# Style-modulated convolutions followed by a top-four mixture-of-experts feed-forward layer

A Trainium2 kernel in raw Bass, and a series of changes to it. Each change is traced through the code, then its result is given.

The kernel first walks over G groups of 128 rows: Tensor runs four convolution layers as split high and low passes, Scalar and Vector evacuate, modulate and split the results, and Sync moves rows in and out. Vector also picks four experts per row, and Pool scatters row ids and weights into the DRAM tensor `lists`. In the second phase each job covers 256 rows of one expert: Pool gathers rows of `h_rows` through the ids in `gid`, Tensor, Scalar and Vector compute the gated feed-forward, and Pool adds `yb` into `out` through the ids in `sid`. Every engine has its own instruction stream, and hand-counted semaphores such as `gather_id`, `b_gathered0`, `scatter_id` and `b_added0` order the work between them and within Pool.

## The inputs

The reference program's inputs, by name, type and shape:

~~~text
x: float32 [128, 32, 512]
cond_512: float32 [128, 64]
L0_cond_weights: float32 [4, 32, 32, 3]
L0_cond_biases: float32 [4, 32]
L0_cond_mod_w: float32 [4, 32, 64]
L0_cond_mod_b: float32 [4, 32]
L0_ffn_gate_w: float32 [16, 512]
L0_ffn_bias: float32 [16]
L0_ffn_Wg: float32 [16, 256, 512]
L0_ffn_Wu: float32 [16, 256, 512]
L0_ffn_Wd: float32 [16, 512, 256]
L0_ffn_Sg: float32 [256, 512]
L0_ffn_Su: float32 [256, 512]
L0_ffn_Sd: float32 [512, 256]
~~~

## The kernel

This version passes the check below. Parts that the changes do not touch are left out, as marked.

~~~python
from contextlib import ExitStack
import concourse.bass as bass
from concourse import mybir
P = 128
F32 = mybir.dt.float32
F32R = mybir.dt.float32r
BF16 = mybir.dt.bfloat16
I32 = mybir.dt.int32
U32 = mybir.dt.uint32
ALU = mybir.AluOpType
ACT = mybir.ActivationFunctionType
AX_X = mybir.AxisListType.X
def mk_adaln_ffn(nc, x, styleT, cw, cb, modT, mod_b, gateT, ebias, Wup, Wdn, Sup, Sdn, out):
    B, C, L = x.shape
    NL, _, _, K = cw.shape
    SD = styleT.shape[0]
    E, _, HC, I2 = Wup.shape
    I, H = I2 // 2, HC * P
    TOPK = 4
    T = B * C
    G = T // P
    NB = P // C
    IC = I // P
    JOB = 2 * P
    MAXJOBS = T // JOB
    assert 2 * MAXJOBS == T // P
    COLS = T // P
    PAD = 2 * P
    TAPS = (3, 6, 3, 6)
    TAP0 = (0, 3, 9, 12)
    NT = sum(TAPS)
    UP, SAME, DOWN, SQ = K, K + 1, K + 3, K + 6
    NM = K + 6
    Q = P // C
    W = 2 * L // Q
    SCALE = 1.0 / float(C * K * K) ** 0.5
    assert L == 512 and H == L and C * NB == P and 2 * I == 512 and NL == 4 and K == 3
    JOBS = TOPK * T // JOB + E
    BK = (1 / 8, 3 / 8, 3 / 8, 1 / 8)
    UPK = tuple(2 * b for b in BK)
    R = 4
    ROUNDS = G // R - 1
    LAST = R * ROUNDS
    assert G % R == 0 and R % 2 == 0
    x_rows = x.rearrange("b c l -> (b c) l")
    h_rows = nc.dram_tensor("h_rows", [T + PAD, H], F32, kind="Internal").ap()
    lists = nc.dram_tensor("lists", [P * E * COLS, 2], F32, kind="Internal").ap()
    with ExitStack() as ctx:
        def sb(name, shape, dt=F32):
            return ctx.enter_context(nc.sbuf_tensor(name, shape, dt))
        def sem(name):
            return ctx.enter_context(nc.semaphore(name))
        bank = [ctx.enter_context(nc.psum_tensor(f"bank{i}", [P, 512], F32)) for i in range(8)]
# ... lines 54 to 60 left out
        tok = sb("tok", [P, R])
        tok_i = sb("tok_i", [P, R], I32)
        pad_i = sb("pad_i", [P, 2], I32)
        wnat = sb("wnat", [P, NL, C, K])
        mats = sb("mats", [P, NT + 4, C])
# ... lines 66 to 107 left out
        zt = [sb("zt_hi", [P, 2, IC, P], F32R), sb("zt_lo", [P, 2, IC, P], F32R)]
        logit = sb("logit", [P, R, E])
        sig = sb("sig", [P, R, E])
        sc = sb("sc", [P, R, E])
        top = sb("top", [P, R, 8])
        topi = sb("topi", [P, R, 8], U32)
        topf = sb("topf", [P, R, TOPK])
        tsum = sb("tsum", [P, R])
        tsum2 = sb("tsum2", [P, R])
        trec = sb("trec", [P, R])
        hot = sb("hot", [P, R, TOPK, E])
        mask = sb("mask", [P, R + 1, E], BF16)
        msum = sb("msum", [P, E], BF16)
        pos = sb("pos", [P, R, E])
        hotpos = sb("hotpos", [P, R, TOPK, E])
        key = sb("key", [P, R, TOPK])
        key_i = sb("key_i", [P, R, TOPK], I32)
        lane_i = sb("lane_i", [P, R, TOPK], I32)
        col_i = sb("col_i", [P, R, TOPK], I32)
        place = sb("place", [P, 3, R, TOPK], I32)
        entry = sb("entry", [P, 3, R, TOPK, 2])
        cnt = sb("cnt", [P, E])
        over = sb("over", [P, E, E])
        njobs = sb("njobs", [P, E])
        before = sb("before", [P, E + 1, E])
        iota_b = sb("iota_b", [P, E + 1], I32)
        iota_bf = sb("iota_bf", [P, E + 1])
        spread = sb("spread", [P, 4, E + 1, E])
        job0 = sb("job0", [P, E + 1])
        rank = sb("rank", [P, E + 1])
        found = sb("found", [P, E + 1, E])
        order = sb("order", [P, E + 1])
        first = sb("first", [P, E + 1])
        beyond = sb("beyond", [P, E + 1])
        table = sb("table", [P, E + 1, 5], I32)
        ahalf = sb("ahalf", [P, E // 2])
        pairs = sb("pairs", [P, 1])
        meta = sb("meta", [P, 3], I32)
        all_ids = sb("all_ids", [P, E * COLS], I32)
        gid = sb("gid", [P, 2], I32)
        sid = sb("sid", [P, 2], I32)
        sid_next = sb("sid_next", [P, 2], I32)
        xg = sb("xg", [P, 2, H])
        yb = sb("yb", [P, 2, H])
        names = ("style_loaded taps_loaded bias_loaded gate_loaded iota_done consts_done dve_step taps_ready mats_ready wsqt_ready "
                 "s_psum diag_t wts_hi wts_lo dem_psum sqrt_done s_ready scales_ready "
                 "raw_loaded w_hi w_lo fill_written "
                 "x_loaded0 x_loaded1 base_loaded0 base_loaded1 x0_hi x0_lo "
                 "l0_done l1_done l2_done l3_done t1_ready t2_ready t3_ready h_ready "
                 "x1_ready x1_stacked x2_ready x3_ready xt_t xt_hi xt_lo up_done sg_ready z_ready "
                 "logits_done sig_ready mask_ready prefix_done place_ready zt_t zt_hi zt_lo down_done "
                 "o_ready h_written0 h_written1 o_written0 o_written1 scattered scattered0 scattered1 "
                 "lists_loaded count_done table_ready ids_ready logit_ready "
                 "gather_id b_gathered0 b_gathered1 b_xt_t b_xt_hi b_xt_lo b_gate b_up b_sg b_z b_zt_hi b_zt_lo "
                 "b_down b_y scatter_id b_added0 b_added1 landed_pool landed_act landed_dve landed_pe landed_sp").split()
        S = {n: sem(n) for n in names}
        LANDS = {nc.gpsimd.engine: "pool", nc.scalar.engine: "act", nc.vector.engine: "dve", nc.tensor.engine: "pe"}
        def land(eng):
            eng.sem_inc(S[f"landed_{LANDS[eng.engine]}"], 1)
        def hi_passes(pe, dst, terms):
            for n, (lhs, rhs, data_moves) in enumerate(terms):
                for a in range(2):
                    r = pe.matmul(dst, lhs[a if data_moves else 0], rhs[0 if data_moves else a],
                                  start=n == 0 and a == 0, stop=False)
            return r
        def lo_passes(pe, dst, terms, last=True):
            for n, (lhs, rhs, data_moves) in enumerate(terms):
                r = pe.matmul(dst, lhs[0 if data_moves else 1], rhs[1 if data_moves else 0],
                              start=False, stop=last and n == len(terms) - 1)
            return r
        def in_lists(value, least, most):
            return nc.s_assert_within(value, least, most, skip_runtime_bounds_check_because=
                                      "an expert has at most MAXJOBS jobs, so its columns are its own in the lists")
        def routed(eng, first_job, other_jobs):
            eng.wait_ge(S["table_ready"], 1)
            turns = eng.value_load(meta[0:1, 0:1], min_val=1, max_val=E // 2)
            experts = eng.value_load(meta[0:1, 1:2], min_val=1, max_val=E)
            with eng.Fori(0, turns) as p:
                first = eng.value_load(table[0:1, bass.ds(p * 2, 1), 2], min_val=0, max_val=JOBS)
                for u in range(2):
                    i = p * 2 + u
                    def one():
                        at = first_job(i, first, 1 - u)
                        end = eng.value_load(table[0:1, bass.ds(i, 1), 3], min_val=1, max_val=JOBS)
                        with eng.If(first + 1 < end):
                            other_jobs(first, end, at, 1 - u)
                        land(eng)
                        return end
                    if u == 0:
                        first = one()
                    else:
                        with eng.If(i < experts):
                            one()
        MATRICES = ((0, 0, K), (1, SAME, 2), (2, DOWN, 3), (None, UP, 1))
# ... lines 202 to 215 left out
        def of_matrices(src, at, m):
            return big[:, at:at + m].rearrange("p t q c -> p (t q c)") if src is None else bank[src][:, 0:m * P]
        def scored(g, u):
            if isinstance(g, int):
                return 1 if g > LAST else R if g >= R and g % R == 0 else 0
            return R if u == 0 else 0
        block = ctx.enter_context(nc.Block())
        @block.sync
        def _(sp):
# ... lines 225 to 237 left out
            sp.dma_start(h_rows[T:T + P, :], zrow[:]).then_inc(S["fill_written"], 16)
            sp.dma_start(lists.rearrange("(p n) w -> p n w", p=P), all_lists[:]).then_inc(S["fill_written"], 16)
            def stack(g):
                sp.wait_ge(S["x1_ready"], g * 2 + 2)
                if not (isinstance(g, int) and g == 0):
                    sp.wait_ge(S["l1_done"], g * 2)
                for q, (plane, src, dst) in enumerate(((1, 0, 1), (0, 0, 0), (1, 0, 0), (0, 1, 0))):
                    n = W - src - dst
                    for b in range(NB):
                        sp.dma_start(x1[C * q:C * q + C, :, b, dst:dst + n].bitcast(F32),
                                     x1p[C * b:C * b + C, :, plane, src:src + n].bitcast(F32)).then_inc(S["x1_stacked"], 16)
# ... lines 249 to 252 left out
            def body(g, par, k, head=False, tail=0):
                if tail < 2:
                    if tail < 1 or g < G - 1:
                        stack(g + 1)
                    if tail < 1 and not (isinstance(g, int) and g == G - 3):
                        sp.wait_ge(S["x0_hi"], g + 2)
                        sp.wait_ge(S["x0_lo"], g + 2)
                        sp.dma_start(xraw[:, 1 - par, :], x_rows[bass.ds(P * (g + 3), P), :]).then_inc(S[f"x_loaded{1 - par}"], 16)
                if not head:
                    sp.wait_ge(S["o_ready"], g)
                    sp.dma_start(out[bass.ds(P * (g - 1), P), :], orow[:, 1 - par, :]).then_inc(S[f"o_written{1 - par}"], 16)
                    if tail < 1:
                        sp.dma_start(xbase[:, 1 - par, :], x_rows[bass.ds(P * (g + 1), P), :]).then_inc(S[f"base_loaded{1 - par}"], 16)
                if tail < 2:
                    sp.wait_ge(S["h_ready"], g + 1)
                    for q in range(Q):
                        sp.dma_start(h_rows[bass.ds(P * g, P), q * (L // Q):(q + 1) * (L // Q)].rearrange("(b c) w -> c b w", b=NB),
                                     hrow[C * q:C * q + C, par]).then_inc(S[f"h_written{par}"], 16)
            def load_expert(number):
                sp.dma_start(wraw[:], Wup[bass.ds(number, 1)].rearrange("a p c i -> p (a c) i")).then_inc(S["raw_loaded"], 16)
                sp.dma_start(wdraw[:], Wdn[bass.ds(number, 1)].rearrange("a p c h -> p (a c) h")).then_inc(S["raw_loaded"], 16)
            body(0, 0, 0, head=True)
            body(1, 1, None)
            body(2, 0, None)
            sp.wait_ge(S["w_lo"], HC + IC)
            load_expert(0)
            with sp.Fori(1, (G - 4) // 2) as it:
                for u in range(2):
                    body(it * 2 + (1 + u), (1 + u) % 2, None)
            body(G - 3, 1, None)
            body(G - 2, 0, None, tail=1)
            sp.dma_start(xbase[:, 1, :], x_rows[P * (G - 1):P * G, :]).then_inc(S["base_loaded1"], 16)
            body(G - 1, 1, None, tail=1)
            body(G, 0, None, tail=2)
            sp.wait_ge(S["scattered"], 16 * TOPK * R * ROUNDS + 16)
            for par in range(2):
                sp.wait_ge(S[f"scattered{par}"], 16 * TOPK * (R // 2))
            sp.dma_start(all_lists[:], lists.rearrange("(p n) w -> p n w", p=P)).then_inc(S["lists_loaded"], 16)
            sp.wait_ge(S["table_ready"], 1)
            experts = sp.value_load(meta[0:1, 1:2], min_val=1, max_val=E)
            with sp.Fori(0, experts) as i:
                sp.wait_ge(S["w_lo"], (i + 2) * (HC + IC))
                load_expert(sp.value_load(table[0:1, bass.ds(i + 1, 1), 0], min_val=0, max_val=E - 1))
            sp.wait_ge(S["raw_loaded"], (experts + 2) * 32)
            sp.sem_inc(S["landed_sp"], 1)
        @block.gpsimd
        def _(pool):
            pool.iota(iota_ei[:], pattern=[[1, E]], base=0, channel_multiplier=0).then_inc(S["iota_done"], 1)
            pool.iota(iota_b[:], pattern=[[1, E + 1]], base=0, channel_multiplier=0).then_inc(S["iota_done"], 1)
            pool.iota(tok_i[:], pattern=[[P, R]], base=0, channel_multiplier=1).then_inc(S["iota_done"], 1)
            pool.iota(pad_i[:], pattern=[[P, 2]], base=T, channel_multiplier=1).then_inc(S["iota_done"], 1)
            pool.memset(ident[:], 0.0).then_inc(S["iota_done"], 1)
            pool.memset(tri[:], 1.0).then_inc(S["iota_done"], 1)
            pool.memset(ones[:], 1.0).then_inc(S["iota_done"], 1)
            pool.wait_ge(S["iota_done"], 7)
            pool.affine_select(out=ident[:], in_=ident[:], compare_op=ALU.not_equal, fill=1.0, base=0,
                               pattern=[[-1, P]], channel_multiplier=1).then_inc(S["iota_done"], 1)
            pool.affine_select(out=tri[:], in_=tri[:], compare_op=ALU.is_gt, fill=0.0, base=0,
                               pattern=[[1, P]], channel_multiplier=-1).then_inc(S["iota_done"], 1)
            pool.wait_ge(S["fill_written"], 16 * 2)
            pool.dma_start(h_rows[T + P:T + 2 * P, :], zrow[:]).then_inc(S["scattered"], 16)
            assert PAD // P == 2
            for n in range(PAD // P):
                pool.dma_start(out[T + P * n:T + P * n + P, :], zrow[:]).then_inc(S[f"b_added{n}"], 16)
            def scatter(home, r, done):
                land(pool)
                for k in range(TOPK):
                    pool.indirect_dma_start(
                        out=lists, out_offset=bass.IndirectOffsetOnAxis(ap=place[:, home, r, k:k + 1], axis=0),
                        in_=entry[:, home, r, k, :], in_offset=None).then_inc(S[done], 16)
            with pool.Fori(0, ROUNDS - 1) as it:
                pool.wait_ge(S["place_ready"], it + 1)
                for r in range(R):
                    if r:
                        pool.wait_ge(S["x2_ready" if r == 2 else "x3_ready"], it * (4 * R) + 4 * (R + 2 + r // 2) + 4)
                    scatter(2, r, "scattered")
            pool.wait_ge(S["place_ready"], ROUNDS)
            scatter(2, 0, "scattered")
            for r in range(R):
                if r:
                    pool.wait_ge(S["x3_ready"], (LAST + r) * 4 + 4)
                    scatter(2, r, "scattered")
                pool.wait_ge(S["place_ready"], ROUNDS + r + 1)
                scatter(r % 2, 0, f"scattered{r % 2}")
            pool.wait_ge(S["table_ready"], 1)
            pool.wait_ge(S["ids_ready"], 1)
            pool.wait_ge(S["h_written0"], 16 * Q * (G // 2))
            pool.wait_ge(S["h_written1"], 16 * Q * (G // 2))
            def column(i):
                return pool.value_load(table[0:1, bass.ds(i, 1), 1], min_val=0, max_val=(E - 1) * COLS)
            def gather(u):
                pool.indirect_dma_start(out=xg[:, u, :], out_offset=None, in_=h_rows,
                                        in_offset=bass.IndirectOffsetOnAxis(ap=gid[:, u:u + 1], axis=0)).then_inc(S[f"b_gathered{u}"], 16)
            pool.tensor_copy(gid[:], all_ids[:, 0:2]).then_inc(S["gather_id"], 1)
            pool.wait_ge(S["gather_id"], 1)
            for u in range(2):
                gather(u)
            pool.wait_ge(S["o_written0"], 16 * (G // 2))
            pool.wait_ge(S["o_written1"], 16 * (G // 2))
            def add(u):
                pool.indirect_dma_start(out=out, out_offset=bass.IndirectOffsetOnAxis(ap=sid[:, u:u + 1], axis=0),
                                        in_=yb[:, u, :], in_offset=None, compute_op=ALU.add).then_inc(S[f"b_added{u}"], 16)
            def add_last(j):
                pool.wait_ge(S["b_added0"], 16 * (j + 1))
                pool.wait_ge(S["b_added1"], 16 * (j + 1))
                pool.wait_ge(S["scatter_id"], j * 2 + 1)
                land(pool)
                pool.tensor_copy(sid[:], sid_next[:]).then_inc(S["scatter_id"], 1)
                for u in range(2):
                    pool.wait_ge(S["scatter_id"], j * 2 + 2)
                    pool.wait_ge(S["b_y"], j * 2 + (1 + u))
                    land(pool)
                    add(u)
            def job(j, here, ahead):
                for u in range(2):
                    pool.wait_ge(S[f"b_gathered{u}"], 16 * (j + 1))
                land(pool)
                pool.tensor_copy(gid[:], all_ids[:, bass.ds(ahead, 2)]).then_inc(S["gather_id"], 1)
                for u in range(2):
                    pool.wait_ge(S["gather_id"], j + 2)
                    pool.wait_ge(S["b_xt_t"], j * 2 + (1 + u))
                    land(pool)
                    gather(u)
                add_last(j)
                pool.tensor_copy(sid_next[:], all_ids[:, bass.ds(here, 2)]).then_inc(S["scatter_id"], 1)
            pool.tensor_copy(sid_next[:], pad_i[:]).then_inc(S["scatter_id"], 1)
            experts = pool.value_load(meta[0:1, 1:2], min_val=1, max_val=E)
            with pool.Fori(0, experts) as i:
                here, ahead = column(i), column(i + 1)
                first = pool.value_load(table[0:1, bass.ds(i, 1), 2], min_val=0, max_val=JOBS)
                last = pool.value_load(table[0:1, bass.ds(i, 1), 4], min_val=0, max_val=JOBS - 1)
                with pool.If(first < last):
                    with pool.Fori(first, last) as j:
                        at = in_lists((j - first) * 2 + here, 0, E * COLS - 4)
                        job(j, at, at + 2)
                job(last, in_lists((last - first) * 2 + here, 0, E * COLS - 2), ahead)
            jobs = pool.value_load(meta[0:1, 2:3], min_val=1, max_val=JOBS)
            add_last(jobs)
            pool.wait_ge(S["b_added0"], 16 * (jobs + 2))
            pool.wait_ge(S["b_added1"], 16 * (jobs + 2))
            pool.wait_ge(S["b_gathered0"], 16 * (jobs + 1))
            pool.wait_ge(S["b_gathered1"], 16 * (jobs + 1))
        @block.scalar
        def _(act):
            def weights_hi(n, b, c):
                dst = wup[b][0][:, c, :] if c < HC else wdn[b][0][:, c - HC, :]
                raw = wraw[:, c, :] if c < HC else wdraw[:, c - HC, :]
                if c == 0:
                    act.wait_ge(S["raw_loaded"], n * 32 + 32)
                act.activation(dst, raw, ACT.Copy).then_inc(S["w_hi"], 1)
            for q in range(Q):
                act.dma_start(modb[C * q:C * q + C, :], mod_b.rearrange("l c -> c l"), allow_slow_non_contiguous=True).then_inc(S["bias_loaded"], 16)
                act.dma_start(cbias[C * q:C * q + C, :], cb.rearrange("l c -> c l"), allow_slow_non_contiguous=True).then_inc(S["bias_loaded"], 16)
            act.dma_start(biasrow[:], ebias.rearrange("(a e) -> a e", a=1).broadcast_to([P, E])).then_inc(S["bias_loaded"], 16)
            act.wait_ge(S["taps_ready"], 1)
            matrices(act, range(Q // 2, Q), lambda dst, src: act.activation(dst, src, ACT.Copy)).then_inc(S["mats_ready"], 1)
            for n, (src, at, m) in enumerate(MATRICES):
                act.wait_ge(S["diag_t"], n + 1) if src is not None else act.wait_ge(S["mats_ready"], 2)
                act.activation(cwt[0][:, at:at + m, :].rearrange("p t m -> p (t m)"), of_matrices(src, at, m),
                               ACT.Copy).then_inc(S["wts_hi"], 1)
            def first_in(g, par, k):
                act.wait_ge(S[f"x_loaded{par}"], 16 * (k + 1))
                land(act)
                act.activation(x0[0][:, 1:L + 1], xraw[:, par, :], ACT.Copy, scale=own[:, 0, bass.ds(g, 1)]).then_inc(S["x0_hi"], 1)
            def evac(g, samples, src, dst, l, done):
                for n, b in enumerate(samples):
                    r = act.activation(dst[:, n], src[:, n], ACT.Identity, scale=cA[:, l, bass.ds(g * NB + b, 1)],
                                       bias=cB[:, l, bass.ds(g * NB + b, 1)])
                r.then_inc(done, 1)
            def layer0(g):
                act.wait_ge(S["l0_done"], g + 1)
                if not (isinstance(g, int) and g == 0):
                    act.wait_ge(S["x1_ready"], g * 2)
                land(act)
                act.activation(t1[:], bank[0][:].rearrange("p (w two) -> p two w", two=2), ACT.Identity,
                               scale=own[:, 1, bass.ds(g, 1)], bias=own[:, 2, bass.ds(g, 1)]).then_inc(S["t1_ready"], 1)
            def body(g, u, par, k, tail=0):
                early = isinstance(g, int)
# ... lines 431 to 437 left out
                if tail < 2:
                    for ph in range(2):
                        act.wait_ge(S["l1_done"], g * 2 + (ph + 1))
                        if stage:
                            act.wait_ge(S["x2_ready"], g * 4 - 2 + 2 * ph)
                        land(act)
                        evac(g, (2 * ph, 2 * ph + 1), bank[1 + ph][:].rearrange("p (b w) -> p b w", b=2),
                             t2[:, 2 * ph:2 * ph + 2, :], 1, S["t2_ready"])
# ... lines 446 to 453 left out
                for ph in range(2):
# ... lines 455 to 457 left out
                    if tail < 2:
                        act.wait_ge(S["l2_done"], g * 2 + (ph + 1))
                        if stage:
                            act.wait_ge(S["x3_ready"], g * 4 - 2 + 2 * ph)
                        land(act)
                        evac(g, (2 * ph, 2 * ph + 1), bank[3 + ph][:].rearrange("p (b w) -> p b w", b=2),
                             t3[:, 2 * ph:2 * ph + 2, :], 2, S["t3_ready"])
# ... lines 465 to 497 left out
            def turned_in(j, u):
                act.wait_ge(S["b_xt_t"], j * 2 + (u + 1))
                act.activation(xt[0][:, u].rearrange("p c t -> p (c t)"), bank[4 + u][:], ACT.Copy).then_inc(S["b_xt_hi"], 1)
            for u in range(2):
                turned_in(0, u)
            def job(j, ahead, b):
                def w(*chunks):
                    for c in chunks if ahead is not None else ():
                        weights_hi(ahead, 1 - b, c)
                def gate(c):
                    act.wait_ge(S["b_gate"], j * 2 + (c + 1))
                    act.activation(sg[:, c, :], bank[2 * c][:, 0:JOB], ACT.Sigmoid).then_inc(S["b_sg"], 1)
                def z_in(c):
                    act.wait_ge(S["b_z"], j * 2 + (c + 1))
                    act.activation(zt[0][:, :, c, :], z[:, c, :].rearrange("p (u t) -> p u t", u=2), ACT.Copy).then_inc(S["b_zt_hi"], 1)
                gate(0)
                w(0)
                z_in(0)
                w(1)
                gate(1)
                w(2)
                z_in(1)
                for u in range(2):
                    turned_in(j + 1, u)
                w(3, 4, 5)
            def first_job(i, first, b):
                job(first, i + 2, b)
            def other_jobs(first, end, at, b):
                with act.Fori(first + 1, end) as j:
                    job(j, None, b)
            routed(act, first_job, other_jobs)
        @block.vector
        def _(dve):
            count = [0]
            def link(ins):
                ins.then_inc(S["dve_step"], 1)
                count[0] += 1
                dve.wait_ge(S["dve_step"], count[0])
# ... lines 536 to 558 left out
            def owns(n, a):
                for b in range(NB):
                    rows = slice(C * b, C * b + C)
                    r = dve.tensor_copy(own[rows, n, :], a[rows, 0, :].rearrange("p (g b) -> p g b", b=NB)[:, :, b])
                return r
# ... lines 564 to 600 left out
            def first_in(g, par, k):
                dve.wait_ge(S["x0_hi"], g + 1)
                dve.scalar_tensor_tensor(out=x0[1][:, 1:L + 1], in0=xraw[:, par, :], scalar=own[:, 0, bass.ds(g, 1)],
                                         in1=x0[0][:, 1:L + 1].bitcast(F32), op0=ALU.mult, op1=ALU.subtract).then_inc(S["x0_lo"], 1)
            first_in(0, 0, None)
            dve.wait_ge(S["sqrt_done"], 1)
            def inverse(l):
                return dve.reciprocal(d[:, l:l + 2].rearrange("p l g -> p (l g)"), dv[:, l:l + 2].rearrange("p l g -> p (l g)"))
# ... lines 609 to 628 left out
            def weights_lo(n, b, c):
                dst = wup[b][1][:, c, :] if c < HC else wdn[b][1][:, c - HC, :]
                hi = wup[b][0][:, c, :] if c < HC else wdn[b][0][:, c - HC, :]
                raw = wraw[:, c, :] if c < HC else wdraw[:, c - HC, :]
                dve.wait_ge(S["w_hi"], n * (HC + IC) + (c + 1))
                dve.tensor_tensor(dst, raw, hi.bitcast(F32), ALU.subtract).then_inc(S["w_lo"], 1)
            base = [count[0], 0, None]
            def step(ins):
                base[1] += 1
                ins.then_inc(S["dve_step"], 1)
                dve.wait_ge(S["dve_step"], base[0] + base[1] if base[2] is None else base[2] + base[1])
            def minus(lo, src, hi):
                return dve.tensor_tensor(lo, src, hi.bitcast(F32), ALU.subtract)
            def layer0(g):
                dve.wait_ge(S["t1_ready"], g + 1)
                if not (isinstance(g, int) and g == 0):
                    dve.wait_ge(S["x1_stacked"], g * (16 * Q * NB))
                dve.tensor_copy(x1p[:, 0], t1[:]).then_inc(S["x1_ready"], 1)
                dve.wait_ge(S["x1_ready"], g * 2 + 1)
                minus(x1p[:, 1], t1[:], x1p[:, 0]).then_inc(S["x1_ready"], 1)
            across = lambda a, n: a.rearrange("p r (a e) -> p r a e", a=1).broadcast_to([P, a.shape[1], n, a.shape[2]])
            every = lambda a, n: a.rearrange("p (a e) -> p a e", a=1).broadcast_to([P, n, a.shape[1]])
            def choose(number, many):
                dve.wait_ge(S["sig_ready"], number)
                step(dve.tensor_tensor(sc[:, 0:many], sig[:, 0:many], every(biasrow[:], many), ALU.add))
                land(dve)
                for r in range(many):
                    ins = dve.max(top[:, r], sc[:, r])
                step(ins)
                dve.reduce_sum(tsum[:, 0:many], top[:, 0:many, 0:TOPK], AX_X)
                for r in range(many):
                    ins = dve.max_index(topi[:, r], top[:, r], sc[:, r])
                step(ins)
            def mark(home, scatters, many):
                step(dve.tensor_copy(topf[:, 0:many], topi[:, 0:many, 0:TOPK]))
                dve.tensor_scalar(tsum2[:, 0:many], tsum[:, 0:many], 1e-20, None, ALU.add)
# ... lines 665 to 674 left out
                dve.tensor_scalar(tok[:], tok[:], float(P * many), None, ALU.add)
            def settle(number, home, many):
                dve.wait_ge(S["prefix_done"], number)
                with nc.allow_low_precision(reason="counts up to the number of groups"):
                    if many == R:
# ... lines 680 to 690 left out
                land(dve)
                dve.tensor_tensor(place[:, home, 0:many], lane_i[:, 0:many], col_i[:, 0:many], ALU.add).then_inc(S["place_ready"], 1)
            def body(g, it, u, par, k, tail=0):
                early = isinstance(g, int)
                stage = tail < 3 and not (early and g == 0)
# ... lines 696 to 707 left out
                if tail < 2:
                    for ph in range(2):
# ... lines 710 to 712 left out
                        step(dve.tensor_tensor(ends, ends, edge[:, bass.ds(g * NB + 2 * ph, 2), :], ALU.add))
                        dve.tensor_copy(x2[0][:, two, 0:W], t2[:, two, :]).then_inc(S["x2_ready"], 1)
                        dve.wait_ge(S["x2_ready"], g * 4 + (2 * ph + 1))
                        minus(x2[1][:, two, 0:W], t2[:, two, :], x2[0][:, two, 0:W]).then_inc(S["x2_ready"], 1)
                if stage:
                    dve.wait_ge(S["sg_ready"], g)
                    step(dve.tensor_tensor(z[:, 0, :], sg[:, 0, :], bank[6][:, 0:I], ALU.mult))
                    dve.tensor_tensor(z[:, 0, :], z[:, 0, :], bank[6][:, I:2 * I], ALU.mult).then_inc(S["z_ready"], 1)
                for ph in range(2):
# ... lines 722 to 725 left out
                    if tail < 2:
# ... lines 727 to 737 left out
                        if ph == 1:
                            dve.tensor_copy(x3[0][half, 1, :, 0], t3f[half])
                        dve.tensor_copy(planes[0], turned).then_inc(S["x3_ready"], 1)
                        dve.wait_ge(S["x3_ready"], g * 4 + (2 * ph + 1))
                        if ph == 1:
                            minus(x3[1][half, 1, :, 0], t3f[half], x3[0][half, 1, :, 0])
                        minus(planes[1], turned, planes[0]).then_inc(S["x3_ready"], 1)
                if stage:
                    dve.wait_ge(S["logits_done"], g)
# ... lines 747 to 762 left out
                if stage:
                    dve.wait_ge(S["down_done"], g)
                    dve.wait_ge(S[f"base_loaded{1 - par}"], (k + 1) * 16)
                    if not (early and g < 3):
                        dve.wait_ge(S[f"o_written{1 - par}"], k * 16)
                    dve.tensor_tensor(orow[:, 1 - par, :], xbase[:, 1 - par, :], bank[5][:], ALU.add).then_inc(S["o_ready"], 1)
            assert P * E * COLS == P << 9 and COLS * P == T and P == 1 << 7
            layer0(0)
# ... lines 771 to 818 left out
            dve.wait_ge(S["lists_loaded"], 16)
            dve.tensor_copy(all_ids[:], all_lists[:, :, 0]).then_inc(S["ids_ready"], 1)
            for c in range(3, HC + IC):
                weights_lo(1, 1, c)
            def turned_in(j, u):
                dve.wait_ge(S["b_xt_hi"], j * 2 + (u + 1))
                dve.tensor_tensor(xt[1][:, u].rearrange("p c t -> p (c t)"), bank[4 + u][:],
                                  xt[0][:, u].rearrange("p c t -> p (c t)").bitcast(F32), ALU.subtract).then_inc(S["b_xt_lo"], 1)
            dve.memset(yb[:].rearrange("p u h -> p (u h)"), 0.0).then_inc(S["b_y"], 2)
            for u in range(2):
                turned_in(0, u)
            def job(j, ahead, b, at):
                def w(*chunks):
                    for c in chunks if ahead is not None else ():
                        weights_lo(ahead, 1 - b, c)
                def glu(c):
                    dve.wait_ge(S["b_sg"], j * 2 + (c + 1))
                    dve.tensor_tensor(z[:, c, :], sg[:, c, :], bank[2 * c][:, 0:JOB], ALU.mult).then_inc(S["dve_step"], 1)
                    dve.wait_ge(S["b_up"], j * 2 + (c + 1))
                    dve.wait_ge(S["dve_step"], j * 2 + (count[0] + c + 1))
                    dve.tensor_tensor(z[:, c, :], z[:, c, :], bank[2 * c + 1][:, 0:JOB], ALU.mult).then_inc(S["b_z"], 1)
                def z_in(c):
                    dve.wait_ge(S["b_zt_hi"], j * 2 + (c + 1))
                    minus(zt[1][:, :, c, :], z[:, c, :].rearrange("p (u t) -> p u t", u=2), zt[0][:, :, c, :]).then_inc(S["b_zt_lo"], 1)
                def weighted(u):
                    dve.wait_ge(S["b_down"], j * 2 + (u + 1))
                    dve.wait_ge(S[f"b_added{u}"], 16 * (j + 2))
                    dve.tensor_scalar(yb[:, u, :], bank[6 + u][:], all_lists[:, bass.ds(at + u, 1), 1], None,
                                      ALU.mult).then_inc(S["b_y"], 1)
                glu(0)
                w(0)
                z_in(0)
                w(1)
                glu(1)
                z_in(1)
                for u in range(2):
                    turned_in(j + 1, u)
                weighted(0)
                weighted(1)
                w(2, 3, 4, 5)
            def first_job(i, first, b):
                at = dve.value_load(table[0:1, bass.ds(i, 1), 1], min_val=0, max_val=(E - 1) * COLS)
                job(first, i + 2, b, at)
                return at
            def other_jobs(first, end, at, b):
                with dve.Fori(first + 1, end) as j:
                    job(j, None, b, in_lists((j - first) * 2 + at, 0, E * COLS - 2))
            routed(dve, first_job, other_jobs)
        @block.tensor
        def _(pe):
# ... lines 869 to 882 left out
            def up(u, b):
                return [([x[:, u, c, :] for x in xt], [w[:, c, :] for w in wup[b]], False) for c in range(HC)]
            def down(u, b):
                return [([x[:, u, c, :] for x in zt], [w[:, c, :] for w in wdn[b]], False) for c in range(IC)]
            def turn_z(u, dst):
                for c in range(IC):
                    r = pe.transpose(dst[:, P * c:P * c + P], z[:, u, P * c:P * c + P], ident[:])
                return r
            def layer0(g):
                if isinstance(g, int) and g == 0:
                    pe.wait_ge(S["wts_lo"], len(MATRICES))
                else:
                    pe.wait_ge(S["t1_ready"], g)
                same = [([w[:, k, :] for w in cwt], [x[:, k:k + L] for x in x0], True) for k in range(K)]
                pe.wait_ge(S["x0_hi"], g + 1)
                hi_passes(pe, bank[0][:], same)
                pe.wait_ge(S["x0_lo"], g + 1)
                lo_passes(pe, bank[0][:], same).then_inc(S["l0_done"], 1)
            def columns(m, rows, data):
                return [w[0:rows, m, :] for w in cwt], [data(a) for a in range(2)], True
            def body(g, it, u, tail=0):
                early = isinstance(g, int)
                stage = tail < 3 and not (early and g == 0)
# ... lines 906 to 915 left out
                if many:
                    pe.wait_ge(S["mask_ready"], number)
                    pe.wait_ge(S["zt_lo"], g - 1)
                    pe.matmul(bank[7][:, 0:many * E], tri[:], mask[:, 0:many], start=True, stop=False)
# ... lines 920 to 924 left out
                if stage:
                    pe.wait_ge(S["h_ready"], g)
                    if not (early and g == 1):
                        pe.wait_ge(S["o_ready"], g - 1)
                    for c in range(HC):
                        r = pe.transpose(bank[5][:, P * c:P * c + P], hrow[:, 1 - par, c, :], ident[:])
# ... lines 931 to 954 left out
                if tail < 2:
                    if stage:
                        pe.wait_ge(S["t3_ready"], g * 2)
                    for ph in range(2):
# ... lines 959 to 962 left out
                        first = [columns(SAME + 1, P, lambda a: x2[a][:, :, 0])]
                        pe.wait_ge(S["x2_ready"], g * 4 + (2 * ph + 1))
                        if ph == 1:
                            hi_passes(pe, bank[1][:, 0:NB], first)
                        hi_passes(pe, dst, terms)
                        pe.wait_ge(S["x2_ready"], g * 4 + (2 * ph + 2))
                        if ph == 1:
                            lo_passes(pe, bank[1][:, 0:NB], first)
                        lo_passes(pe, dst, terms).then_inc(S["l2_done"], 1)
                if stage:
                    pe.wait_ge(S["z_ready"], g)
                    if many:
                        pe.wait_ge(S["place_ready"], number)
                    turn_z(0, bank[7]).then_inc(S["zt_t"], 1)
                if stage:
# ... lines 978 to 992 left out
                if tail < 2:
                    pe.wait_ge(S["t2_ready"], g * 2 + 1)
                    dst = bank[1][:].rearrange("p (b w) -> p b w", b=NB)
                    terms = [columns(DOWN, P, lambda a: x3[a][:, 1, :, 0:W // 2]),
                             columns(DOWN + 1, P, lambda a: x3[a][:, 0, :, 1:W // 2 + 1]),
                             columns(DOWN + 2, P, lambda a: x3[a][:, 1, :, 1:W // 2 + 1])]
                    pe.wait_ge(S["x3_ready"], g * 4 + 3)
                    hi_passes(pe, dst, terms)
                    pe.wait_ge(S["x3_ready"], g * 4 + 4)
                    lo_passes(pe, dst, terms).then_inc(S["l3_done"], 1)
            layer0(0)
# ... lines 1004 to 1008 left out
            for g in range(LAST, G + 2):
                body(g, None, g, tail=max(0, g - G + 2))
            pe.wait_ge(S["place_ready"], ROUNDS + R)
            pe.matmul(bank[7][:, 0:E], ones[:], mask[:, R], start=True, stop=True).then_inc(S["count_done"], 1)
            def turn_in(j, u):
                pe.wait_ge(S[f"b_gathered{u}"], 16 * (j + 1))
                if isinstance(j, int):
                    pe.wait_ge(S["o_ready"], G)
                else:
                    pe.wait_ge(S["b_xt_lo"], j * 2 + (u - 1))
                for c in range(HC):
                    r = pe.transpose(bank[4 + u][:, P * c:P * c + P], xg[:, u, P * c:P * c + P], ident[:])
                r.then_inc(S["b_xt_t"], 1)
            pe.wait_ge(S["w_lo"], 2 * (HC + IC))
            for u in range(2):
                turn_in(0, u)
            def job(j, ahead, b):
                tokens = [x.rearrange("p u c t -> p c u t") for x in xt]
                def up_turned(col):
                    return [([w[:, c, col:col + P] for w in wup[b]], [x[:, c] for x in tokens], True) for c in range(HC)]
                if ahead is not None:
                    pe.wait_ge(S["w_lo"], ahead * (HC + IC))
                pe.wait_ge(S["b_xt_hi"], j * 2 + 2)
                for c in range(IC):
                    for n, done in enumerate(("b_gate", "b_up")):
                        dst = bank[2 * c + n][:, 0:JOB].rearrange("p (u t) -> p u t", u=2)
                        terms = up_turned(I * n + P * c)
                        for k, (lhs, rhs, _) in enumerate(terms):
                            for a in range(2):
                                pe.matmul(dst, lhs[a], rhs[0], start=k == 0 and a == 0, stop=False)
                        if c == 0 and n == 0:
                            pe.wait_ge(S["b_xt_lo"], j * 2 + 2)
                        for k, (lhs, rhs, _) in enumerate(terms):
                            r = pe.matmul(dst, lhs[0], rhs[1], start=False, stop=k == HC - 1)
                        r.then_inc(S[done], 1)
                for u in range(2):
                    turn_in(j + 1, u)
                for c in range(IC):
                    for u in range(2):
                        if c == 0:
                            pe.wait_ge(S["b_y"], j * 2 + (u + 1))
                        pe.wait_ge(S["b_zt_hi"], j * 2 + (c + 1))
                        for a in range(2):
                            pe.matmul(bank[6 + u][:], zt[0][:, u, c, :], wdn[b][a][:, c, :], start=c == 0 and a == 0, stop=False)
                        pe.wait_ge(S["b_zt_lo"], j * 2 + (c + 1))
                        r = pe.matmul(bank[6 + u][:], zt[1][:, u, c, :], wdn[b][0][:, c, :], start=False, stop=c == IC - 1)
                        if c == IC - 1:
                            r.then_inc(S["b_down"], 1)
            def first_job(i, first, b):
                job(first, i + 2, b)
            def other_jobs(first, end, at, b):
                with pe.Fori(first + 1, end) as j:
                    job(j, None, b)
            routed(pe, first_job, other_jobs)
def _laid_out(inputs):
# ... lines 1064 to 1066 left out
    NB = P // x.shape[1]
    E, I, H = Wg.shape
# ... lines 1069 to 1085 left out
def kernel(**inputs):
# ... lines 1087 to 1092 left out
    for name, laid in _laid_out({n: _np.asarray(a) for n, a in inputs.items()}).items():
        a = _np.ascontiguousarray(laid)
        arrays[f"in_{name}"] = a
        args.append(nc.dram_tensor(f"in_{name}", a.shape, _mybir.dt.from_np(a.dtype), kind="ExternalInput").ap())
    B, C, L = inputs["x"].shape
    out = nc.dram_tensor("out_rows", [B * C + 256, L], _mybir.dt.float32, kind="ExternalOutput").ap()
# ... lines 1099 to 1102 left out
~~~

## The check

Each version is built for the chip and then run in the instruction-level simulator with its race detector on. The run must end, and the outputs must be finite and agree with the reference within bounds. A version can fail by a data race (a PSUM bank conflict among them), a semaphore race, a deadlock, NaN or inf, wrong values, a read of memory that it has not written, or a refusal by the build. The simulator fills memory that was never written with NaN and refuses most reads of bytes that still belong to an earlier tile.

## Change 1, to the kernel above

~~~diff
--- before.py
+++ after.py
@@ -144,9 +144,9 @@
         pairs = sb("pairs", [P, 1])
         meta = sb("meta", [P, 3], I32)
         all_ids = sb("all_ids", [P, E * COLS], I32)
-        gid = sb("gid", [P, 2], I32)
-        sid = sb("sid", [P, 2], I32)
-        sid_next = sb("sid_next", [P, 2], I32)
+        gid = sb("gid", [P, 2, 1], I32)
+        sid = sb("sid", [P, 2, 1], I32)
+        sid_next = sb("sid_next", [P, 2, 1], I32)
         xg = sb("xg", [P, 2, H])
         yb = sb("yb", [P, 2, H])
         names = ("style_loaded taps_loaded bias_loaded gate_loaded iota_done consts_done dve_step taps_ready mats_ready wsqt_ready "
@@ -342,40 +342,44 @@
                 return pool.value_load(table[0:1, bass.ds(i, 1), 1], min_val=0, max_val=(E - 1) * COLS)
             def gather(u):
                 pool.indirect_dma_start(out=xg[:, u, :], out_offset=None, in_=h_rows,
-                                        in_offset=bass.IndirectOffsetOnAxis(ap=gid[:, u:u + 1], axis=0)).then_inc(S[f"b_gathered{u}"], 16)
-            pool.tensor_copy(gid[:], all_ids[:, 0:2]).then_inc(S["gather_id"], 1)
-            pool.wait_ge(S["gather_id"], 1)
+                                        in_offset=bass.IndirectOffsetOnAxis(ap=gid[:, u, :], axis=0)).then_inc(S[f"b_gathered{u}"], 16)
+            for u in range(2):
+                pool.tensor_copy(gid[:, u, :], all_ids[:, u:u + 1]).then_inc(S["gather_id"], 1)
+            pool.wait_ge(S["gather_id"], 2)
             for u in range(2):
                 gather(u)
             pool.wait_ge(S["o_written0"], 16 * (G // 2))
             pool.wait_ge(S["o_written1"], 16 * (G // 2))
             def add(u):
-                pool.indirect_dma_start(out=out, out_offset=bass.IndirectOffsetOnAxis(ap=sid[:, u:u + 1], axis=0),
+                pool.indirect_dma_start(out=out, out_offset=bass.IndirectOffsetOnAxis(ap=sid[:, u, :], axis=0),
                                         in_=yb[:, u, :], in_offset=None, compute_op=ALU.add).then_inc(S[f"b_added{u}"], 16)
             def add_last(j):
                 pool.wait_ge(S["b_added0"], 16 * (j + 1))
                 pool.wait_ge(S["b_added1"], 16 * (j + 1))
-                pool.wait_ge(S["scatter_id"], j * 2 + 1)
+                pool.wait_ge(S["scatter_id"], j * 4 + 2)
                 land(pool)
-                pool.tensor_copy(sid[:], sid_next[:]).then_inc(S["scatter_id"], 1)
                 for u in range(2):
-                    pool.wait_ge(S["scatter_id"], j * 2 + 2)
+                    pool.tensor_copy(sid[:, u, :], sid_next[:, u, :]).then_inc(S["scatter_id"], 1)
+                for u in range(2):
+                    pool.wait_ge(S["scatter_id"], j * 4 + 4)
                     pool.wait_ge(S["b_y"], j * 2 + (1 + u))
                     land(pool)
                     add(u)
             def job(j, here, ahead):
                 for u in range(2):
                     pool.wait_ge(S[f"b_gathered{u}"], 16 * (j + 1))
-                land(pool)
-                pool.tensor_copy(gid[:], all_ids[:, bass.ds(ahead, 2)]).then_inc(S["gather_id"], 1)
+                    land(pool)
+                    pool.tensor_copy(gid[:, u, :], all_ids[:, bass.ds(ahead + u, 1)]).then_inc(S["gather_id"], 1)
                 for u in range(2):
-                    pool.wait_ge(S["gather_id"], j + 2)
+                    pool.wait_ge(S["gather_id"], j * 2 + (3 + u))
                     pool.wait_ge(S["b_xt_t"], j * 2 + (1 + u))
                     land(pool)
                     gather(u)
                 add_last(j)
-                pool.tensor_copy(sid_next[:], all_ids[:, bass.ds(here, 2)]).then_inc(S["scatter_id"], 1)
-            pool.tensor_copy(sid_next[:], pad_i[:]).then_inc(S["scatter_id"], 1)
+                for u in range(2):
+                    pool.tensor_copy(sid_next[:, u, :], all_ids[:, bass.ds(here + u, 1)]).then_inc(S["scatter_id"], 1)
+            for u in range(2):
+                pool.tensor_copy(sid_next[:, u, :], pad_i[:, u:u + 1]).then_inc(S["scatter_id"], 1)
             experts = pool.value_load(meta[0:1, 1:2], min_val=1, max_val=E)
             with pool.Fori(0, experts) as i:
                 here, ahead = column(i), column(i + 1)
~~~

The change gives `gid`, `sid` and `sid_next` a trailing dimension of one and fills each with two one-column copies, rescaling the `gather_id` and `scatter_id` waits. Two things are to be checked: whether each `gather_id` and `scatter_id` wait equals the count after the copies it depends on, and whether no column of `gid`, `sid` or `sid_next` is overwritten while a gather, add or copy still reads it.

The opening loop issues two one-column copies, so `gather_id` is 2 before the opening gathers. Job `j` enters with 2j + 2; its copies make it 2j + 3 and 2j + 4, which are the values of `j * 2 + (3 + u)`. The Trainium skill's GPSIMD page says each core takes Pool instructions in order and completion needs all eight cores, so column 0 counts first. For `scatter_id`, the `pad_i` pair gives 2, `add_last(j)` waits for 4j + 2, its `sid` pair gives 4j + 4, and the closing `sid_next` pair gives 4(j + 1) + 2. Each wait equals its count.

Column `u` of `gid` is read by `gather(u)`, issued j + 1 times before the refill, and `b_gathered{u}` is awaited at 16 * (j + 1). A `gather(1)` still in flight reads only column 1. `b_added{u}` starts at 16 and gains 16 per add, so 16 * (j + 1) covers every earlier reader of `sid`. `sid_next` is rewritten after the wait for 4j + 4, which covers both copies that read it. No column is overwritten early.

Verdict: it passes the check.

Result: the version passed the check.

## Change 2, on top of change 1

~~~diff
--- before.py
+++ after.py
@@ -368,10 +368,10 @@
             def job(j, here, ahead):
                 for u in range(2):
                     pool.wait_ge(S[f"b_gathered{u}"], 16 * (j + 1))
-                    land(pool)
-                    pool.tensor_copy(gid[:, u, :], all_ids[:, bass.ds(ahead + u, 1)]).then_inc(S["gather_id"], 1)
+                land(pool)
+                pool.tensor_copy(gid[:], all_ids[:, bass.ds(ahead, 2)]).then_inc(S["gather_id"], 1)
                 for u in range(2):
-                    pool.wait_ge(S["gather_id"], j * 2 + (3 + u))
+                    pool.wait_ge(S["gather_id"], j + 2)
                     pool.wait_ge(S["b_xt_t"], j * 2 + (1 + u))
                     land(pool)
                     gather(u)
~~~

The change makes `job` refill `gid` with one two-column copy and wait for `gather_id` at `j + 2`, keeping the two opening copies. Two things are to be checked: whether `j + 2` is reached only once the copy of job `j` has completed, and whether `gid[:]`, now of shape `[P, 2, 1]`, matches `all_ids[:, bass.ds(ahead, 2)]` as a copy operand.

The opening loop still issues two copies, each with `.then_inc(S["gather_id"], 1)`, so the count is 2 before job 0. Each job now issues one copy, so job `j` enters with j + 2 and its own copy makes j + 3. `pool.wait_ge(S["gather_id"], j + 2)` is therefore met before that copy completes; in job 0 the opening pair alone meets it. The `b_xt_t` wait follows Tensor's transposes of rows gathered earlier, and `land(pool)` only increments. The Trainium skill's GPSIMD page says consecutive Pool instructions are no barrier between cores, so program order does not cover the read.

`gid[:]` names 128 partitions of 2 × 1 int32 and `all_ids[:, bass.ds(ahead, 2)]` 128 partitions of 2. The trailing dimension of one adds no step, so the elements pair up, and both `b_gathered` waits protect the earlier readers.

The first `gather(0)` in `job` thus reads `gid` while the copy just before it is unsynchronised: a data race.

Verdict: it fails with a data race.

Result: the version failed with a data race.

~~~text
RaceCondition: Single-core race (core 0)
READ(gid) without proper synchronization with prior op WRITE(gid) which is Pool instruction #152, but this READ is only synchronized with Pool instructions through #147.
Prior Instruction I-752 :  PL TensorCopy out=[dt.int32@gid_set:[[2, 128], [1, 2]]] in=[dt.int32@all_ids_set:R[Pool_tmp_763][[512, 128], [1, 2]]]  update:S[gather_id]++1
Current Instruction I-776 :  PL DMACopy out=[dt.float32@xg_set:[[1024, 128], [1, 512]]] in=[dt.float32@h_rows_set:[[512, 4352], [1, 512]], dt.int32@gid_set:[[2, 128], [1, 1]], R[Pool_last_index_774]] queue=qPoolDynamic mode=Copy oob_is_err=True cce_op=AluOpType.bypass single_packet=False ant_dge_precooked=False  update:S[b_gathered0]+=16
~~~

## Change 3, to the kernel above

~~~diff
--- before.py
+++ after.py
@@ -144,9 +144,9 @@
         pairs = sb("pairs", [P, 1])
         meta = sb("meta", [P, 3], I32)
         all_ids = sb("all_ids", [P, E * COLS], I32)
-        gid = sb("gid", [P, 2], I32)
-        sid = sb("sid", [P, 2], I32)
-        sid_next = sb("sid_next", [P, 2], I32)
+        gid = sb("gid", [P, 2, 1], I32)
+        sid = sb("sid", [P, 2, 1], I32)
+        sid_next = sb("sid_next", [P, 2, 1], I32)
         xg = sb("xg", [P, 2, H])
         yb = sb("yb", [P, 2, H])
         names = ("style_loaded taps_loaded bias_loaded gate_loaded iota_done consts_done dve_step taps_ready mats_ready wsqt_ready "
@@ -342,9 +342,10 @@
                 return pool.value_load(table[0:1, bass.ds(i, 1), 1], min_val=0, max_val=(E - 1) * COLS)
             def gather(u):
                 pool.indirect_dma_start(out=xg[:, u, :], out_offset=None, in_=h_rows,
-                                        in_offset=bass.IndirectOffsetOnAxis(ap=gid[:, u:u + 1], axis=0)).then_inc(S[f"b_gathered{u}"], 16)
-            pool.tensor_copy(gid[:], all_ids[:, 0:2]).then_inc(S["gather_id"], 1)
-            pool.wait_ge(S["gather_id"], 1)
+                                        in_offset=bass.IndirectOffsetOnAxis(ap=gid[:, u, :], axis=0)).then_inc(S[f"b_gathered{u}"], 16)
+            for u in range(2):
+                pool.tensor_copy(gid[:, u, :], all_ids[:, u:u + 1]).then_inc(S["gather_id"], 1)
+            pool.wait_ge(S["gather_id"], 2)
             for u in range(2):
                 gather(u)
             pool.wait_ge(S["o_written0"], 16 * (G // 2))
~~~

The change gives `gid`, `sid` and `sid_next` a trailing dimension and splits only the opening `gid` copy in two, leaving `job`, `add` and `add_last` as they were. Two things are to be checked: whether the `gather_id` wait at `j + 2` in `job` covers that job's own copy, and whether the unchanged uses of `gid[:]`, `sid_next[:]` and `sid[:, u:u + 1]` fit the new shapes.

The opening now issues two copies into `gid`, each adding 1 to `gather_id`, and waits for 2. `job` still issues the single copy `pool.tensor_copy(gid[:], all_ids[:, bass.ds(ahead, 2)])`, so it enters job `j` with j + 2 and its copy makes j + 3. Its wait is still `j + 2`, already met on entry: 2 in job 0, 3 in job 1. The `b_gathered` waits stand before the copy, and `b_xt_t` counts transposes of rows fetched earlier, so neither covers it. The Trainium skill's GPSIMD page says a Pool instruction does not hold back the next one and asks for a wait on the producer's semaphore.

`gid[:]` and `sid_next[:]` hold 2 × 1 ids per partition against two-column sources, and `sid[:, u:u + 1]` holds one, so the element counts agree. `scatter_id` keeps one opening increment and two per job, matching `j * 2 + 1` and `j * 2 + 2`.

What breaks is `gid`: `gather(0)` in `job` reads it without waiting for that job's copy, which is a data race.

Verdict: it fails with a data race.

Result: the version failed with a data race.

~~~text
RaceCondition: Single-core race (core 0)
READ(gid) without proper synchronization with prior op WRITE(gid) which is Pool instruction #151, but this READ is only synchronized with Pool instructions through #147.
Prior Instruction I-751 :  PL TensorCopy out=[dt.int32@gid_set:[[2, 128], [1, 2]]] in=[dt.int32@all_ids_set:R[Pool_tmp_762][[512, 128], [1, 2]]]  update:S[gather_id]++1
Current Instruction I-775 :  PL DMACopy out=[dt.float32@xg_set:[[1024, 128], [1, 512]]] in=[dt.float32@h_rows_set:[[512, 4352], [1, 512]], dt.int32@gid_set:[[2, 128], [1, 1]], R[Pool_last_index_773]] queue=qPoolDynamic mode=Copy oob_is_err=True cce_op=AluOpType.bypass single_packet=False ant_dge_precooked=False  update:S[b_gathered0]+=16
~~~
